# A change to a kernel

A Trainium2 kernel in raw Bass. Each change is traced through the code before it is run; then its result is given, and at the end why.

## The inputs

From the reference program:

~~~python
kernel_name = 'mk_seq_preln_d1_jaxref_r8_fae5c9'
_drawn_inputs = setup_inputs
def setup_inputs(seed: int=0):
    np.random.seed(seed)
    _w = jnp.asarray
    def _L0_attn_setup():
        import math
        import jax, jax.numpy as jnp
        import numpy as np
        B, T, D = (2, 256, 256)
        H = 16
        HD = D // H
        key = jax.random.key(seed)
        k1, k2, k3 = jax.random.split(key, 3)
        x = jax.random.normal(k1, (B, T, D), dtype=jnp.float32)
        w_attn = jax.random.normal(k2, (D, 3 * D), dtype=jnp.float32) * (1.0 / math.sqrt(D))
        w_proj = jax.random.normal(k3, (D, D), dtype=jnp.float32) * (1.0 / math.sqrt(D))
        return {'x': x, 'w_attn': w_attn, 'w_proj': w_proj}
    _L0_attn_in = _L0_attn_setup()
    def _L0_ffn_setup():
        import jax, jax.numpy as jnp
        import numpy as np
        from jax import lax
        H = 256
        I = 128
        E = 32
        K = 4
        SH_I = 256
        EPS = 1e-06
        def _rmsnorm(x, w, eps=EPS):
            var = jnp.mean(jnp.square(x.astype(jnp.float32)), axis=-1, keepdims=True)
            return (x * lax.rsqrt(var + eps)).astype(x.dtype) * w
        key = jax.random.key(seed)
        ks = jax.random.split(key, 8)
        s = lambda d: 1.0 / np.sqrt(d)
        return {'x': jax.random.normal(ks[0], (2, 256, H), jnp.float32), 'norm_w': jnp.ones((H,), jnp.float32), 'router_w': jax.random.normal(ks[1], (E, H), jnp.float32) * s(H), 'w1': jax.random.normal(ks[2], (E, H, 2 * I), jnp.float32) * s(H), 'w2': jax.random.normal(ks[3], (E, I, H), jnp.float32) * s(I), 'sg': jax.random.normal(ks[4], (H, SH_I), jnp.float32) * s(H), 'su': jax.random.normal(ks[5], (H, SH_I), jnp.float32) * s(H), 'sd': jax.random.normal(ks[6], (SH_I, H), jnp.float32) * s(SH_I)}
    _L0_ffn_in = _L0_ffn_setup()
    _d = {'L0_attn_x': _L0_attn_in['x'], 'L0_attn_w_attn': _L0_attn_in['w_attn'], 'L0_attn_w_proj': _L0_attn_in['w_proj'], 'L0_ffn_norm_w': _L0_ffn_in['norm_w'], 'L0_ffn_router_w': _L0_ffn_in['router_w'], 'L0_ffn_w1': _L0_ffn_in['w1'], 'L0_ffn_w2': _L0_ffn_in['w2'], 'L0_ffn_sg': _L0_ffn_in['sg'], 'L0_ffn_su': _L0_ffn_in['su'], 'L0_ffn_sd': _L0_ffn_in['sd']}
    _x0 = _d['L0_attn_x']
    _d['L0_attn_x'] = jax.random.normal(jax.random.fold_in(jax.random.key(seed), 1), (1, 1024, 256), dtype=_x0.dtype)
    del _x0
    return _d
def setup_inputs(seed=0):
    import zlib
    import numpy as np
    out = dict(_drawn_inputs(seed))
    spreads = {'L0_ffn_norm_w': (1.0, 0.2)}
    factors = {}
    for name, (base, spread) in spreads.items():
        noise = np.random.default_rng([zlib.crc32(name.encode()), seed]).standard_normal(out[name].shape)
        drawn = base * np.exp(spread * noise) if base else spread * noise
        out[name] = jnp.asarray(drawn.astype(out[name].dtype))
    for name, factor in factors.items():
        out[name] = (out[name] * factor).astype(out[name].dtype)
    return out
~~~

## The kernel

This version passes the check below. Parts that the changes do not touch are left out, as marked.

~~~python
from contextlib import ExitStack
import concourse.bass as bass
from concourse import mybir
F32 = mybir.dt.float32
F32R = mybir.dt.float32r
BF16 = mybir.dt.bfloat16
I32 = mybir.dt.int32
U32 = mybir.dt.uint32
ALU = mybir.AluOpType
ACT = mybir.ActivationFunctionType
X = mybir.AxisListType.X
P = 128
T, D = 1024, 256
TILES = T // P
DC = D // P
HEADS, HD = 16, 16
QK_SCALE = HD ** -0.5
PARTS = 6
ROWS = 2 + PARTS * HD
VW = HD + 1
EXPERTS, TOPK, INNER = 32, 4, 128
MAX_BLOCKS = (T * TOPK + EXPERTS * (P - 1)) // P
SLOTS = MAX_BLOCKS * P
REGION = T + P
ZERO_ROW = EXPERTS * REGION
PAD_TILE = TILES - 2
RING = 4
OFF_PAD = 5
P_RING = 4
EPS_LN, EPS_RMS = 1e-5, 1e-6
NEG = -1e30
def max_units():
    units, first, last = [], [], []
    for i in range(TILES):
        first.append(len(units))
        width = (i + 1) * P
        w0 = min(width, 512)
        per = 512 // w0
        for a in range(0, HEADS, per):
            units.append((i, list(range(a, a + per)), 0, w0, 0, width <= 512))
# ... lines 41 to 47 left out
def prob_units():
    units, first = [], []
    for i in range(TILES):
        first.append(len(units))
        per = 2 if i < 4 else 1
        for h in range(0, HEADS, per):
            units.append((i, list(range(h, h + per))))
    return units, first
def layer(nc, x, w_attn, w_proj, norm_w, router_w, w1, w2, sg, su, sd, out):
    A_UNITS, A_FIRST, A_LAST = max_units()
    B_UNITS, B_FIRST = prob_units()
    NB = len(B_UNITS)
    STEPS = NB + 10
# ... lines 61 to 102 left out
    with ctx:
# ... lines 104 to 106 left out
        def sb(name, shape, dt, at=None):
            size = int(mybir.dt.size(dt))
            for n in shape[1:]:
                size *= n
            if at is None:
                at = cursor[0]
                cursor[0] += size + (-size) % 64
                assert cursor[0] <= end, (name, cursor[0], end)
            return nc.alloc_sbuf_tensor_at(name, shape, dt, offset=at)
        KB = 1024
# ... lines 117 to 146 left out
        pos_onehot = sb("pos_onehot", [P, TILES * TOPK, P], BF16, st_at)
        block_onehot = sb("block_onehot", [P, TILES * TOPK, MAX_BLOCKS], BF16, st_at + 8 * KB)
        block_row = sb("block_row", [P, 2, TILES * TOPK, MAX_BLOCKS], BF16, feat_at)
# ... lines 150 to 175 left out
        powers = sb("powers", [P, 16], F32)
        iota_row = sb("iota_row", [P, P], F32)
        iota_e, iota_b = iota_row[:, 0:EXPERTS], iota_row[0:1, 0:MAX_BLOCKS]
        partition = sb("partition", [P, 1], F32)
        spare_row = sb("spare_row", [P, MAX_BLOCKS], F32)
        row_base = sb("row_base", [P, TILES * TOPK], F32)
        stats = sb("stats", [P, TILES, 6], F32)
        mean_var = sb("mean_var", [P, TILES, 2], F32)
# ... lines 184 to 197 left out
        top_d = sb("top_d", [P, TILES, TOPK], F32)
        top_e = sb("top_e", [P, TILES, TOPK], F32)
        top_sum = sb("top_sum", [P, TILES], F32)
        top_w = sb("top_w", [P, TILES, TOPK], F32)
        small_at = [k_at + 28 * KB]
        def small(name, shape, dt):
            at = small_at[0]
            small_at[0] += shape[1] * 4 + (-shape[1] * 4) % 64
            assert small_at[0] <= k_at + 32 * KB
            return sb(name, shape, dt, at)
        count_i = small("count_i", [P, 2 * EXPERTS], I32)
        nblk, nblk_end = small("nblk", [P, EXPERTS], F32), small("nblk_end", [P, EXPERTS], F32)
        nblk_start = small("nblk_start", [P, EXPERTS], F32)
        below, below_rows = small("below", [P, EXPERTS], F32), small("below_rows", [P, EXPERTS], F32)
        rows_less = small("rows_less", [P, EXPERTS], F32)
        block_cols = small("block_cols", [P, 4], F32)
        w_off = small("w_off", [1, OFF_PAD + MAX_BLOCKS + RING], I32)
        x_row = small("x_row", [1, 1 + MAX_BLOCKS + 2 * RING], I32)
        place, place_f = small("place", [P, 2 * TILES * TOPK], I32), small("place_f", [P, 2 * TILES * TOPK], F32)
        pair_first = small("pair_first", [P, TILES * TOPK], F32)
        unused = small("unused", [P, MAX_BLOCKS], F32)
        region_base = sb("region_base", [P, EXPERTS], F32)
        slot_i = sb("slot_i", [P, TILES * TOPK], I32)
        row_i = sb("row_i", [P, MAX_BLOCKS], I32)
        xs_dram = nc.dram_tensor("xs_dram", [ZERO_ROW + P, D], F32).ap()
        pair_dram = nc.dram_tensor("pair_dram", [T * TOPK + SLOTS, D], F32).ap()
        ps = ctx.enter_context(nc.psum_tensor("ps", [P, 8, 512], F32))
        def sem(name):
            return ctx.enter_context(nc.semaphore(name))
        x_loaded = [sem(f"x_loaded{n}") for n in range(4)]
        wa_loaded, wp_loaded, router_loaded = sem("wa_loaded"), sem("wp_loaded"), sem("router_loaded")
# ... lines 229 to 231 left out
        pool_step, dve_step = sem("pool_step"), sem("dve_step")
# ... lines 233 to 236 left out
        a_ready, rest_ready = sem("a_ready"), sem("rest_ready")
        b_ready, c_ready, copies_ready, v_ready = sem("b_ready"), sem("c_ready"), sem("copies_ready"), sem("v_ready")
        stacked = [sem("stacked0"), sem("stacked1")]
        stack_ready = [sem("stack_ready_act"), sem("stack_ready_dve")]
        rows_scored, row_maxed, max_joined = sem("rows_scored"), sem("row_maxed"), sem("max_joined")
        max_placed = [sem("max_placed0"), sem("max_placed1")]
        scored, exped, masked, summed = sem("scored"), sem("exped"), sem("masked"), sem("summed")
        sums_cleared, o_copied = sem("sums_cleared"), sem("o_copied")
        misc_made, misc_used = sem("misc_made"), sem("misc_used")
        var_ready, rstd2_ready, h_ready = sem("var_ready"), sem("rstd2_ready"), sem("h_ready")
        base_ready, top_ready, top_exped = sem("base_ready"), sem("top_ready"), sem("top_exped")
        chosen_ready, ranked, slots_ready = sem("chosen_ready"), sem("ranked"), sem("slots_ready")
        offsets_ready, places_ready, places_scaled = sem("offsets_ready"), sem("places_ready"), sem("places_scaled")
        rows_found, rows_ready = sem("rows_found"), sem("rows_ready")
        shared_up, shared_silu, shared_ready = sem("shared_up"), sem("shared_silu"), sem("shared_ready")
        shared_down, shared_added = sem("shared_down"), sem("shared_added")
        scattered, pads_ready, padded = sem("scattered"), sem("pads_ready"), sem("padded")
        cols_ready, cols_turned = sem("cols_ready"), sem("cols_turned")
        xs_loaded = [sem(f"xs_loaded{r}") for r in range(RING)]
        ys_stored = [sem(f"ys_stored{r}") for r in range(RING)]
        xs_turned, xs_ready, gate_up = sem("xs_turned"), sem("xs_ready"), sem("gate_up")
        silu_ready, act_ready, act_turned = sem("silu_ready"), sem("act_ready"), sem("act_turned")
        act_feat_ready, down, ys_ready = sem("act_feat_ready"), sem("down"), sem("ys_ready")
        row_gathered = [sem(f"row_gathered{t}") for t in range(TILES)]
        combined, stored = sem("combined"), sem("stored")
        x_d = x.rearrange("a (t p) d -> p (a t) d", p=P)
        out_d = out.rearrange("a (t p) d -> p (a t) d", p=P)
        def part(j, heads, n, count=1, step=1):
            v = qk_tok[:, j % 2, heads, 2:ROWS].rearrange("p h (s d) -> p h s d", s=PARTS)
            return v[:, :, n:n + (count - 1) * step + 1:step, :]
        queries, keys = slice(0, HEADS), slice(HEADS, 2 * HEADS)
        def over_blocks(engine, step):
            head = 2 * RING - 1
            turns = (MAX_BLOCKS - RING - head) // RING
            for b in range(head):
                step(b, b, b % RING, b // RING)
            with engine.Fori(0, turns) as it:
                for n in range(head, head + RING):
                    step(it * RING + n, n, n % RING, it + n // RING)
            for b in range(head + turns * RING, MAX_BLOCKS + 2):
                step(b, b, b % RING, b // RING)
        block = ctx.enter_context(nc.Block())
        @block.sync
        def _(sp):
# ... lines 281 to 284 left out
            sp.dma_start(wp_sb[:, :, :], w_proj.rearrange("(c p) n -> p c n", p=P)).then_inc(wp_loaded, 16)
            sp.dma_start(nw_sb[:, :], norm_w.rearrange("(a n) -> a n", a=1).broadcast_to([P, D])).then_inc(nw_loaded, 16)
            for dst, src in ((sg_sb, sg), (su_sb, su), (sd_sb, sd)):
                sp.dma_start(dst[:, :, :], src.rearrange("(c p) n -> p c n", p=P)).then_inc(shared_loaded, 16)
# ... lines 289 to 301 left out
            for g in range(0, EXPERTS, 8):
                sp.load(pads, pad_i[0:1, g:g + 8])
                for n in range(8):
                    row = sp.snap(pads[n], min_val=0, max_val=ZERO_ROW - 2 * P)
                    sp.dma_start(xs_dram[bass.ds(row, 2 * P), :].rearrange("(k p) d -> p k d", p=P),
                                 zeros[:, :].unsqueeze(1).broadcast_to([P, 2, D])).then_inc(padded, 16)
            sp.wait_ge(summed, NB)
            sp.dma_start(w2_sb[:, :].rearrange("p (e n) -> p e n", e=EXPERTS),
                         w2.rearrange("e p n -> p e n")).then_inc(w2_loaded, 16)
            rows = [sp.alloc_register(f"row{n}") for n in range(RING)]
            def group(b):
                sp.load(rows, x_row[0:1, bass.ds(b + RING + 1, RING)])
            def load(r, n):
                row = sp.snap(rows[n], min_val=0, max_val=ZERO_ROW)
                sp.dma_start(xs_tok[:, r, :], xs_dram[bass.ds(row, P), :]).then_inc(xs_loaded[r], 16)
            sp.wait_ge(offsets_ready, 2)
            sp.wait_ge(xs_cleared, 16)
            sp.wait_ge(scattered, 16 * TILES * TOPK)
# ... lines 320 to 324 left out
            def step(b, n, r, q):
                g = (r + 1) % RING
                if g == 0:
                    group(b)
                if n + RING < MAX_BLOCKS:
                    sp.wait_ge(xs_turned, b + 1)
                    load(r, g)
            over_blocks(sp, step)
            for r in range(RING):
                sp.wait_ge(ys_stored[r], 16 * len(range(r, MAX_BLOCKS, RING)))
            for t in range(TILES):
                sp.dma_start(gathered[:, TOPK * t:TOPK * (t + 1), :],
# ... lines 337 to 343 left out
        def _(pool):
            steps = [0]
            def link(ins):
                steps[0] += 1
                ins.then_inc(pool_step, 1)
                pool.wait_ge(pool_step, steps[0])
# ... lines 350 to 370 left out
            for g in range(2):
                pool.wait_ge(stats_ready, g + 1)
                pool.tensor_tensor(rstd[:, 4 * g:4 * g + 4], var_eps[:, 4 * g:4 * g + 4], powers[:, 0:4],
                                   ALU.pow).then_inc(rstd_ready, 1)
            both = slice(0, 2 * HEADS)
            for j in range(TILES):
                pool.wait_ge(rest_ready, 2 * (j + 1))
                pool.tensor_copy(part(j, both, 4), rest[:, j % 2, :, :].unsqueeze(2)).then_inc(b_ready, 1)
                pool.wait_ge(b_ready, j + 1)
                pool.tensor_copy(part(j, queries, 3), part(j, queries, 4))
                pool.tensor_copy(part(j, keys, 2), part(j, keys, 4)).then_inc(copies_ready, 1)
            def mask(u):
                i, heads = B_UNITS[u]
                pool.wait_ge(exped, u + 1)
                v = probs[:, u % P_RING, :].rearrange("p (a q) -> p a q", a=2 if len(heads) == 2 else 1)
                v = v[:, :, i * P:(i + 1) * P]
                pool.affine_select(out=v, in_=v, compare_op=ALU.is_ge, fill=0.0, base=0,
                                   pattern=[[0, len(heads)], [1, P]], channel_multiplier=-1).then_inc(masked, 1)
            for u in range(STEPS):
                if u < NB:
                    mask(u)
                for what, i in pool_at[u]:
# ... lines 393 to 398 left out
                                                    h_tok[:, i, :], None).then_inc(scattered, 16)
                        continue
                    pool.wait_ge(var_ready, i + 1)
                    pool.tensor_tensor(rstd2[:, i % 2, :], var_args[:, i % 2, :], powers[:, 0:2],
                                       ALU.pow).then_inc(rstd2_ready, 1)
                    pool.wait_ge(rstd2_ready, i + 1)
                    link(pool.tensor_scalar(ln2[:, :], x_sb[:, i, :], mean_var2[:, i % 2, 0:1], rstd2[:, i % 2, 0:1],
                                            ALU.subtract, ALU.mult))
                    pool.wait_ge(h_ready, i + 1)
                    pool.tensor_tensor(base[:, i, :], x_sb[:, i, :], ln2[:, :], ALU.add).then_inc(base_ready, 1)
                    if i + 1 < TILES:
                        pool.wait_ge(base_ready, i + 1)
            pool.wait_ge(rows_ready, 1)
            for b in range(MAX_BLOCKS):
                pool.wait_ge(ys_ready, b + 1)
                pool.indirect_dma_start(pair_dram, bass.IndirectOffsetOnAxis(row_i[:, b:b + 1], 0),
                                        ys_sb[:, b % RING, :], None).then_inc(ys_stored[b % RING], 16)
        @block.tensor
        def _(pe):
            pe.wait_ge(consts, 1)
            pe.wait_ge(router_loaded, 16)
            for c in range(DC):
                last = pe.transpose(ps[:, 7, c * EXPERTS:(c + 1) * EXPERTS], router_sb[:, c * P:(c + 1) * P],
                                    ident[0:EXPERTS, 0:EXPERTS])
            last.then_inc(router_turned, 1)
            def turn_xn(j):
                pe.wait_ge(xn_ready, j + 1)
                if j >= 2:
                    pe.wait_ge(xn_feat_ready, j - 1)
                for c in range(DC):
                    last = pe.transpose(ps[:, j % 2, c * P:(c + 1) * P], xn[:, j, c * P:(c + 1) * P], ident[:, :])
                last.then_inc(xn_turned, 1)
# ... lines 431 to 443 left out
            def stack(j):
                pe.wait_ge(copies_ready, j + 1)
                pe.wait_ge(c_ready, 2 * (j + 1))
                for g in range(4):
                    n = 2 * j + g // 2
                    if n:
                        pe.wait_ge(stack_ready[g % 2], n)
                    bank = ps[0:ROWS, 6 + g % 2, :].bitcast(BF16)
                    for h in range(8):
                        last = pe.transpose(bank[:, h * P:(h + 1) * P], qk_tok[:, j % 2, 8 * g + h, :], ident_b[:, :])
                    last.then_inc(stacked[g % 2], 1)
# ... lines 455 to 468 left out
            def score_rows(a):
                i, heads, k0, kw, part, diagonal = A_UNITS[a]
                if a >= 2:
                    pe.wait_ge(row_maxed, a - 1)
                for n, h in enumerate(heads):
                    last = pe.matmul(ps[:, a % 2, n * kw:(n + 1) * kw], q_stack[0:ROWS, h, i * P:(i + 1) * P],
                                     k_stack[0:ROWS, h, k0:k0 + kw], start=True, stop=not diagonal)
                    if diagonal:
                        last = pe.matmul(ps[:, a % 2, (n + 1) * kw - P:(n + 1) * kw], ident_b[:, :], future_b[:, :],
                                         start=False, stop=True)
                last.then_inc(rows_scored, 1)
            def turn_max(i):
                if i >= 4:
                    pe.wait_ge(max_joined, i - 3)
                else:
                    pe.wait_ge(row_maxed, A_LAST[i] + 1)
                return pe.transpose(ps[0:HEADS, 7, 0:P], row_max[:, 0, i, :], ident[:, :])
# ... lines 486 to 518 left out
            def job(what, i):
# ... lines 520 to 552 left out
                last.then_inc(misc_made, 1)
            def up(n, half):
                chunk, inner = n // 2, n % 2
                if (n, half) == (0, 0):
                    pe.wait_ge(shared_loaded, 48)
                    pe.wait_ge(row_maxed, len(A_UNITS))
                    pe.wait_ge(exped, NB)
                if n >= 2:
                    pe.wait_ge(shared_ready, n - 1)
                w = (sg_sb, su_sb)[half]
                for c in range(DC):
                    last = pe.matmul(ps[:, 2 * (n % 2) + half, :], w[:, c, inner * P:(inner + 1) * P],
                                     h_feat[:, c, chunk * 512:(chunk + 1) * 512], start=(c == 0), stop=(c == DC - 1))
                if half:
                    last.then_inc(shared_up, 1)
            def shared_out(t):
                if t % 4 == 0:
                    pe.wait_ge(shared_ready, 2 * (t // 4) + 2)
                if t >= 2:
                    pe.wait_ge(shared_added, t - 1)
                for c in range(2):
                    last = pe.matmul(ps[:, (6, 4)[t % 2], 0:D], shared_act[:, c, t * P:(t + 1) * P],
                                     sd_sb[:, c, :], start=(c == 0), stop=(c == 1))
                last.then_inc(shared_down, 1)
# ... lines 577 to 594 left out
            shared_out(0)
            shared_out(1)
            up(2, 0)
            up(2, 1)
            pe.wait_ge(cols_ready, 2)
            for n in range(2):
                last = pe.transpose(ps[0:1, 7, n * P:(n + 1) * P], block_cols[:, n:n + 1], ident[:, :])
            last.then_inc(cols_turned, 1)
            up(3, 0)
            up(3, 1)
            for t in range(2, TILES):
                shared_out(t)
            table = ps[:, 5, 0:MAX_BLOCKS]
            pe.wait_ge(places_ready, 3)
            pe.wait_ge(places_scaled, 1)
            for n in range(TILES * TOPK):
                for half in range(2):
                    last = pe.matmul(table, pos_onehot[:, n, :], block_row[:, half, n, :], start=(n + half == 0),
                                     stop=(n + half == TILES * TOPK))
            last.then_inc(rows_found, 1)
            pe.wait_ge(w1_loaded, 16 * DC)
            pe.wait_ge(w2_loaded, 16)
            pe.wait_ge(offsets_ready, 2)
            pe.wait_ge(shared_ready, 4)
            def turn_x(b, n, r, q):
                pe.wait_ge(xs_loaded[r], 16 * q + 16)
                for c in range(DC):
                    last = pe.transpose(ps[:, 2 + n % 2, c * P:(c + 1) * P], xs_tok[:, r, c * P:(c + 1) * P], ident[:, :])
                last.then_inc(xs_turned, 1)
            offsets = [pe.alloc_register(f"offset{n}") for n in range(2 * RING)]
            def group(b):
                pe.load(offsets, w_off[0:1, bass.ds(b - RING + OFF_PAD, 2 * RING)])
            def offset(back):
                return pe.snap(offsets[RING + back], min_val=0, max_val=(EXPERTS - 1) * D)
            def step(b, n, r, q):
                g = (r - (RING - 1)) % RING
                if g == 0:
                    group(b)
                if n < MAX_BLOCKS:
                    at = offset(g)
                    pe.wait_ge(xs_ready, b + 1)
                    for c in range(DC):
                        last = pe.matmul(ps[:, n % 2, 0:D], xs_feat[:, r, c, :], w1_sb[:, bass.ds(at + c * EXPERTS * D, D)],
                                         start=(c == 0), stop=(c == DC - 1))
                    last.then_inc(gate_up, 1)
                if 1 <= n <= MAX_BLOCKS:
                    pe.wait_ge(act_ready, b)
                    pe.transpose(ps[:, 4 + (n - 1) % 2, 0:P], act_sb[:, (r - 1) % RING, :], ident[:, :]).then_inc(act_turned, 1)
                if n + 2 < MAX_BLOCKS:
                    turn_x(b + 2, n + 2, (r + 2) % RING, q + int(r >= RING - 2))
                if n >= 2:
                    at = offset(g - 2)
                    pe.wait_ge(act_feat_ready, b - 1)
                    pe.matmul(ps[:, 6 + n % 2, 0:D], act_feat[:, (r - 2) % RING, :], w2_sb[:, bass.ds(at, D)],
                              start=True, stop=True).then_inc(down, 1)
            turn_x(0, 0, 0, 0)
            turn_x(1, 1, 1, 0)
            group(-1)
            over_blocks(pe, step)
        @block.scalar
        def _(act):
            act.wait_ge(router_turned, 1)
            act.activation(router_feat[:, :, :].rearrange("p c e -> p (c e)"), ps[:, 7, 0:DC * EXPERTS],
                           ACT.Copy).then_inc(router_ready, 1)
            def turn_xn_copy(j):
                act.wait_ge(xn_turned, j + 1)
                act.activation(xn_feat[:, :, j * P:(j + 1) * P],
                               ps[:, j % 2, 0:D].rearrange("p (c q) -> p c q", c=DC), ACT.Copy).then_inc(xn_feat_ready, 1)
            turn_xn_copy(0)
            for j in range(TILES + 1):
                if j + 1 < TILES:
                    turn_xn_copy(j + 1)
                if j < TILES:
# ... lines 668 to 670 left out
                    if j >= 2:
                        act.wait_ge(stacked[1], 2 * (j - 1))
                    for heads, first, step, scale in ((queries, 0, 1, QK_SCALE), (keys, 1, 2, 1.0)):
                        act.activation(part(j, heads, first, 3, step),
                                       ps[:, 2 + j % 2, heads.start * HD:heads.stop * HD].rearrange(
                                           "p (h d) -> p h d", d=HD).unsqueeze(2).broadcast_to([P, HEADS, 3, HD]),
                                       ACT.Copy, scale=scale).then_inc(a_ready, 1)
                if j:
                    for g, dst in enumerate((q_stack, k_stack)):
                        act.wait_ge(stacked[0], 2 * (j - 1) + g + 1)
                        act.activation(dst[0:ROWS, 0:8, (j - 1) * P:j * P],
                                       ps[0:ROWS, 6, :].bitcast(BF16).rearrange("p (h q) -> p h q", h=8),
                                       ACT.Copy).then_inc(stack_ready[0], 1)
            def exp(u):
                i, heads = B_UNITS[u]
# ... lines 686 to 697 left out
            def job(what, i):
                act.wait_ge(misc_made, turn[what.replace("copy", "turn"), i] + 1)
                dst = y_feat[:, :, :] if what == "y_copy" else h_feat[:, :, i * P:(i + 1) * P]
                act.activation(dst, ps[:, 7, 0:D].rearrange("p (c q) -> p c q", c=DC), ACT.Copy).then_inc(misc_used, 1)
            def silu(n):
                chunk, inner = n // 2, n % 2
                act.wait_ge(shared_up, n + 1)
                act.activation(shared_sig[:, inner, chunk * 512:(chunk + 1) * 512], ps[:, 2 * (n % 2), :],
                               ACT.Silu).then_inc(shared_silu, 1)
            for u in range(STEPS):
                for i in act_first[u]:
                    act.wait_ge(summed, B_FIRST[i + 1] if i + 1 < TILES else NB)
                    if i:
                        act.wait_ge(misc_made, turn["o_turn", i - 1] + 1)
                    act.activation(o_sb[:, :, :].rearrange("p g q -> p (g q)"), ps[:, 6, :], ACT.Copy).then_inc(o_copied, 1)
                if u < NB:
                    exp(u)
                for what, i in act_at[u]:
                    job(what, i)
                if u in act_fill:
                    silu(act_fill[u])
            act.wait_ge(top_ready, TILES)
            act.activation(top_e[:, :, :], top_d[:, :, :], ACT.Exp).then_inc(top_exped, 1)
            silu(2)
            silu(3)
            act.wait_ge(places_ready, 2)
            act.activation(block_row[:, 1, :, :], block_onehot[:, :, :], ACT.Copy, scale=partition[:, 0:1]).then_inc(places_scaled, 1)
            def step(b, n, r, q):
                if n < MAX_BLOCKS:
                    act.wait_ge(gate_up, b + 1)
                    act.activation(silu_sb[:, r, :], ps[:, n % 2, 0:P], ACT.Silu).then_inc(silu_ready, 1)
                if n + 2 < MAX_BLOCKS:
                    turn_x_copy(b + 2, n + 2, (r + 2) % RING)
            def turn_x_copy(b, n, r):
                act.wait_ge(xs_turned, b + 1)
                act.activation(xs_feat[:, r, :, :].rearrange("p c q -> p (c q)"), ps[:, 2 + n % 2, 0:D],
                               ACT.Copy).then_inc(xs_ready, 1)
            turn_x_copy(0, 0, 0)
            turn_x_copy(1, 1, 1)
            over_blocks(act, step)
        @block.vector
        def _(dve):
            steps = [0]
            def link(ins):
                steps[0] += 1
                ins.then_inc(dve_step, 1)
                dve.wait_ge(dve_step, steps[0])
            def note(ins):
                steps[0] += 1
                ins.then_inc(dve_step, 1)
            note(dve.memset(qk_tok[:, :, 0:HEADS, 0:2], 0.0))
            dve.memset(qk_tok[:, :, HEADS:2 * HEADS, 0:2], 1.0).then_inc(stack_consts, 1)
            for g in range(2):
                for j in range(4 * g, 4 * g + 4):
                    dve.wait_ge(x_loaded[j // 2], 16)
                    note(dve.bn_stats(stats[:, j, :], x_sb[:, j, :]))
                dve.wait_ge(dve_step, steps[0])
                for j in range(4 * g, 4 * g + 4):
                    note(dve.bn_aggr(mean_var[:, j, :], stats[:, j, :]))
                dve.wait_ge(dve_step, steps[0])
                dve.tensor_scalar(var_eps[:, 4 * g:4 * g + 4], mean_var[:, 4 * g:4 * g + 4, 1], EPS_LN, None,
                                  ALU.add).then_inc(stats_ready, 1)
            def normalise(j):
                dve.wait_ge(rstd_ready, j // 4 + 1)
                dve.tensor_scalar(xn[:, j, :], x_sb[:, j, :], mean_var[:, j, 0:1], rstd[:, j:j + 1],
                                  ALU.subtract, ALU.mult).then_inc(xn_ready, 1)
            normalise(0)
            normalise(1)
            for j in range(TILES + 1):
                if j + 2 < TILES:
                    normalise(j + 2)
                if j < TILES:
# ... lines 770 to 772 left out
                    for heads, scale in ((queries, QK_SCALE), (keys, 1.0)):
                        dve.scalar_tensor_tensor(out=rest[:, j % 2, heads, :],
                                                 in0=ps[:, 2 + j % 2, heads.start * HD:heads.stop * HD].rearrange(
                                                     "p (h d) -> p h d", d=HD), scalar=scale,
                                                 in1=qk_tok[:, j % 2, heads, 2 + HD:2 + 2 * HD],
                                                 op0=ALU.mult, op1=ALU.subtract).then_inc(rest_ready, 1)
                    dve.wait_ge(v_made, j + 1)
                    if j == 0:
# ... lines 781 to 799 left out
            def maximum(a):
                i, heads, k0, kw, part, _ = A_UNITS[a]
                dve.wait_ge(rows_scored, a + 1)
                dve.tensor_reduce(row_max[:, part, i, heads[0]:heads[-1] + 1],
                                  ps[:, a % 2, 0:len(heads) * kw].rearrange("p (h k) -> p h k", h=len(heads)),
                                  X, ALU.max).then_inc(row_maxed, 1)
            def job(what, i):
# ... lines 807 to 818 left out
                elif what == "norm":
# ... lines 820 to 824 left out
                    dve.tensor_tensor(y_tok[:, :].rearrange("p (h d) -> p h d", h=HEADS), sums[:, :, 0:HD],
                                      denom[:, :].unsqueeze(2).broadcast_to([P, HEADS, HD]), ALU.mult).then_inc(misc_used, 1)
                elif what == "residual":
                    dve.wait_ge(misc_made, turn["proj", i] + 1)
# ... lines 829 to 838 left out
                    dve.scalar_tensor_tensor(out=var_args[:, i % 2, 1:2], in0=var_args[:, i % 2, 0:1], scalar=EPS_RMS,
                                             in1=var, op0=ALU.mult, op1=ALU.add).then_inc(var_ready, 1)
                elif what == "h":
                    dve.wait_ge(rstd2_ready, i + 1)
                    link(dve.tensor_scalar(h_raw[:, :], x_sb[:, i, :], mean_var2[:, i % 2, 0:1], rstd2[:, i % 2, 1:2],
                                           ALU.subtract, ALU.mult))
                    if i == 0:
                        dve.wait_ge(nw_loaded, 16)
                    dve.tensor_tensor(h_tok[:, i, :], h_raw[:, :], nw_sb[:, :], ALU.mult).then_inc(h_ready, 1)
                    dve.wait_ge(h_ready, i + 1)
                elif what == "top":
# ... lines 850 to 860 left out
                    with nc.allow_low_precision(reason="a token chooses an expert once or not: 0 or 1"):
                        dve.tensor_reduce(chosen[:, i, :], onehot[:, i, :, :].rearrange("p k e -> p e k"),
                                          X, ALU.add).then_inc(chosen_ready, 1)
                elif what == "slot":
                    dve.wait_ge(misc_made, turn["rank", i] + 1)
                    if i == PAD_TILE:
                        dve.tensor_tensor(pad_i[:, :], ps[0:1, 7, EXPERTS:2 * EXPERTS], region_base[0:1, :],
                                          ALU.add).then_inc(pads_ready, 1)
                    dve.tensor_tensor(slot_te[:, :], ps[:, 7, 0:EXPERTS], region_base[:, :], ALU.add).then_inc(misc_used, 1)
                    dve.wait_ge(misc_used, turn["rank", i] + 1)
                    link(dve.tensor_tensor(slot_of[:, :, :], onehot[:, i, :, :],
                                           slot_te[:, :].unsqueeze(1).broadcast_to([P, TOPK, EXPERTS]), ALU.mult))
                    link(dve.tensor_reduce(slot_f[:, i, :], slot_of[:, :, :], X, ALU.add))
                    dve.tensor_copy(slot_i[:, TOPK * i:TOPK * (i + 1)], slot_f[:, i, :]).then_inc(slots_ready, 1)
            def shared(n):
                chunk, inner = n // 2, n % 2
                cols = slice(chunk * 512, (chunk + 1) * 512)
                dve.wait_ge(shared_silu, n + 1)
                dve.tensor_tensor(shared_act[:, inner, cols], shared_sig[:, inner, cols], ps[:, 2 * (n % 2) + 1, :],
                                  ALU.mult).then_inc(shared_ready, 1)
            for a in range(A_LAST[0] + 1):
                maximum(a)
# ... lines 883 to 885 left out
            for u in range(STEPS):
# ... lines 887 to 891 left out
                if u in dve_fill:
                    shared(dve_fill[u])
            dve.wait_ge(misc_made, turn["rank", TILES - 1] + 1)
            counts = ps[:, 7, EXPERTS:2 * EXPERTS]
            link(dve.tensor_scalar(count_i[:, 0:EXPERTS], counts, float(P - 1), None, ALU.add))
            link(dve.tensor_scalar(count_i[:, EXPERTS:], count_i[:, 0:EXPERTS], 7, None, ALU.arith_shift_right))
            link(dve.tensor_copy(nblk[:, :], count_i[:, EXPERTS:]))
            note(dve.tensor_scalar(rows_less[:, :], nblk[:, :], -float(P), float(REGION), ALU.mult, ALU.add))
            link(dve.tensor_tensor_scan(nblk_end[:, :], nblk[:, :], zeros[:, 0:EXPERTS], 0.0, ALU.add, ALU.add))
            note(dve.tensor_tensor(nblk_start[:, :], nblk_end[:, :], nblk[:, :], ALU.subtract))
            link(dve.tensor_scalar(below[:, :], nblk_end[:, :], partition[:, 0:1], None, ALU.is_le))
            note(dve.tensor_reduce(block_cols[:, 2:3], below[:, :], X, ALU.add))
            link(dve.tensor_tensor(below_rows[:, :], below[:, :], rows_less[:, :], ALU.mult))
            link(dve.tensor_reduce(block_cols[:, 3:4], below_rows[:, :], X, ALU.add))
            dve.tensor_scalar(block_cols[:, 0:1], block_cols[:, 2:3], float(EXPERTS - 1), float(D), ALU.min,
                              ALU.mult).then_inc(cols_ready, 1)
            link(dve.scalar_tensor_tensor(out=block_cols[:, 3:4], in0=partition[:, :], scalar=float(P),
                                          in1=block_cols[:, 3:4], op0=ALU.mult, op1=ALU.add))
            dve.tensor_scalar(block_cols[:, 1:2], block_cols[:, 3:4], float(ZERO_ROW), None, ALU.min).then_inc(cols_ready, 1)
            note(dve.memset(w_off[:, :], 0))
            link(dve.memset(x_row[:, :], 0))
            def add_shared(t):
                dve.wait_ge(shared_down, t + 1)
                dve.wait_ge(base_ready, t + 1)
                dve.tensor_tensor(base[:, t, :], base[:, t, :], ps[:, (6, 4)[t % 2], 0:D],
                                  ALU.add).then_inc(shared_added, 1)
            add_shared(0)
            add_shared(1)
            dve.wait_ge(cols_turned, 1)
            dve.tensor_copy(w_off[:, OFF_PAD:OFF_PAD + MAX_BLOCKS], ps[0:1, 7, 0:MAX_BLOCKS]).then_inc(offsets_ready, 1)
            dve.tensor_copy(x_row[:, 1:1 + MAX_BLOCKS], ps[0:1, 7, P:P + MAX_BLOCKS]).then_inc(offsets_ready, 1)
            shared(2)
            shared(3)
            for t in range(2, TILES):
                add_shared(t)
            pairs = TILES * TOPK
            note(dve.tensor_scalar(place[:, 0:pairs], slot_i[:, :], P - 1, None, ALU.bitwise_and))
            note(dve.tensor_scalar(place[:, pairs:], slot_i[:, :], 7, None, ALU.arith_shift_right))
            link(dve.scalar_tensor_tensor(out=nblk_start[:, :], in0=region_base[:, :], scalar=-1.0 / P,
                                          in1=nblk_start[:, :], op0=ALU.mult, op1=ALU.add))
            note(dve.tensor_copy(place_f[:, :], place[:, :]))
            link(dve.tensor_tensor(pair_start[:, :, :], onehot[:, :, :, :].rearrange("p t k e -> p (t k) e"),
                                   nblk_start[:, :].unsqueeze(1).broadcast_to([P, pairs, EXPERTS]), ALU.mult))
            link(dve.tensor_reduce(pair_first[:, :], pair_start[:, :, :], X, ALU.add))
            link(dve.tensor_tensor(place_f[:, pairs:], place_f[:, pairs:], pair_first[:, :], ALU.add))
            dve.tensor_tensor(pos_onehot[:, :, :], iota_row[:, :].unsqueeze(1).broadcast_to([P, pairs, P]),
                              place_f[:, 0:pairs].unsqueeze(2).broadcast_to([P, pairs, P]),
                              ALU.is_equal).then_inc(places_ready, 1)
            dve.tensor_tensor(block_onehot[:, :, :],
                              iota_row[:, 0:MAX_BLOCKS].unsqueeze(1).broadcast_to([P, pairs, MAX_BLOCKS]),
                              place_f[:, pairs:].unsqueeze(2).broadcast_to([P, pairs, MAX_BLOCKS]),
                              ALU.is_equal).then_inc(places_ready, 1)
            dve.wait_ge(places_ready, 2)
            dve.tensor_tensor(block_row[:, 0, :, :], block_onehot[:, :, :],
                              row_base[:, :].unsqueeze(2).broadcast_to([P, pairs, MAX_BLOCKS]),
                              ALU.mult).then_inc(places_ready, 1)
            dve.wait_ge(top_exped, 1)
            link(dve.tensor_reduce(top_sum[:, :], top_e[:, :, :], X, ALU.add))
            link(dve.reciprocal(top_sum[:, :], top_sum[:, :]))
            note(dve.tensor_tensor(top_w[:, :, :], top_e[:, :, :],
                                   top_sum[:, :].unsqueeze(2).broadcast_to([P, TILES, TOPK]), ALU.mult))
            dve.wait_ge(rows_found, 1)
            table = ps[:, 5, 0:MAX_BLOCKS]
            link(dve.scalar_tensor_tensor(out=unused[:, :], in0=table, scalar=float(P), in1=spare_row[:, :],
                                          op0=ALU.is_lt, op1=ALU.mult))
            dve.scalar_tensor_tensor(out=row_i[:, :], in0=table, scalar=-float(P), in1=unused[:, :],
                                     op0=ALU.add, op1=ALU.add).then_inc(rows_ready, 1)
            def step(b, n, r, q):
                if 1 <= n <= MAX_BLOCKS:
                    dve.wait_ge(act_turned, b)
                    dve.tensor_copy(act_feat[:, (r - 1) % RING, :], ps[:, 4 + (n - 1) % 2, 0:P]).then_inc(act_feat_ready, 1)
                if n < MAX_BLOCKS:
                    dve.wait_ge(silu_ready, b + 1)
                    dve.tensor_tensor(act_sb[:, r, :], silu_sb[:, r, :], ps[:, n % 2, P:2 * P], ALU.mult).then_inc(act_ready, 1)
                if n >= 2:
                    r2 = (r - 2) % RING
                    dve.wait_ge(down, b - 1)
                    if n - 2 >= RING:
                        dve.wait_ge(ys_stored[r2], 16 * (q if r >= 2 else q - 1))
                    dve.tensor_copy(ys_sb[:, r2, :], ps[:, 6 + n % 2, 0:D]).then_inc(ys_ready, 1)
            over_blocks(dve, step)
            for t in range(TILES):
                dve.wait_ge(row_gathered[t], 16)
                for k in range(TOPK):
                    ins = dve.scalar_tensor_tensor(out=base[:, t, :], in0=gathered[:, TOPK * t + k, :],
                                                   scalar=top_w[:, t, k:k + 1], in1=base[:, t, :],
                                                   op0=ALU.mult, op1=ALU.add)
                    if k < TOPK - 1:
                        link(ins)
                    else:
                        ins.then_inc(combined, 1)
_INS = ["L0_attn_x", "L0_attn_w_attn", "L0_attn_w_proj", "L0_ffn_norm_w", "L0_ffn_router_w", "L0_ffn_w1",
        "L0_ffn_w2", "L0_ffn_sg", "L0_ffn_su", "L0_ffn_sd"]
def kernel(**inputs):
# ... lines 986 to 991 left out
    for name in _INS:
        a = _np.ascontiguousarray(inputs[name])
        arrays[f"in_{name}"] = a
        args.append(nc.dram_tensor(f"in_{name}", a.shape, _mybir.dt.from_np(a.dtype), kind="ExternalInput").ap())
    args.append(nc.dram_tensor("out_x", (1, T, D), F32, kind="ExternalOutput").ap())
# ... lines 997 to 1000 left out
~~~

## The check

Each version is built for the chip and then run in the instruction-level simulator with its race detector on. The run must end, and the outputs must be finite and agree with the reference within bounds. A version can fail by a data race, a semaphore race, a deadlock, NaN or inf, wrong values, a read of memory that it has not written, or a refusal by the build. The simulator fills memory that was never written with NaN and refuses most reads of bytes that still belong to an earlier tile.

## Change 1, to the kernel above

~~~diff
--- before.py
+++ after.py
@@ -25,6 +25,7 @@
 ZERO_ROW = EXPERTS * REGION
 PAD_TILE = TILES - 2
 RING = 4
+TABLE_STEP = 2
 OFF_PAD = 5
 P_RING = 4
 EPS_LN, EPS_RMS = 1e-5, 1e-6
@@ -213,7 +214,9 @@
         block_cols = small("block_cols", [P, 4], F32)
         w_off = small("w_off", [1, OFF_PAD + MAX_BLOCKS + RING], I32)
         x_row = small("x_row", [1, 1 + MAX_BLOCKS + 2 * RING], I32)
-        place, place_f = small("place", [P, 2 * TILES * TOPK], I32), small("place_f", [P, 2 * TILES * TOPK], F32)
+        place = small("place", [P, 2 * TILES * TOPK], I32)
+        place_b, block_b = small("place_b", [P, TILES * TOPK], BF16), small("block_b", [P, TILES * TOPK], BF16)
+        iota_row_b = small("iota_row_b", [P, P], BF16)
         pair_first = small("pair_first", [P, TILES * TOPK], F32)
         unused = small("unused", [P, MAX_BLOCKS], F32)
         region_base = sb("region_base", [P, EXPERTS], F32)
@@ -246,7 +249,8 @@
         var_ready, rstd2_ready, h_ready = sem("var_ready"), sem("rstd2_ready"), sem("h_ready")
         base_ready, top_ready, top_exped = sem("base_ready"), sem("top_ready"), sem("top_exped")
         chosen_ready, ranked, slots_ready = sem("chosen_ready"), sem("ranked"), sem("slots_ready")
-        offsets_ready, places_ready, places_scaled = sem("offsets_ready"), sem("places_ready"), sem("places_scaled")
+        offsets_ready, places_ready = sem("offsets_ready"), sem("places_ready")
+        places_scaled = [sem("rows_scaled"), sem("places_scaled")]
         rows_found, rows_ready = sem("rows_found"), sem("rows_ready")
         shared_up, shared_silu, shared_ready = sem("shared_up"), sem("shared_silu"), sem("shared_ready")
         shared_down, shared_added = sem("shared_down"), sem("shared_added")
@@ -408,6 +412,11 @@
                     pool.tensor_tensor(base[:, i, :], x_sb[:, i, :], ln2[:, :], ALU.add).then_inc(base_ready, 1)
                     if i + 1 < TILES:
                         pool.wait_ge(base_ready, i + 1)
+            pool.wait_ge(places_ready, 1)
+            pool.wait_ge(shared_up, 4)
+            pool.tensor_tensor(block_row[:, 0, :, :], block_onehot[:, :, :],
+                               row_base[:, :].unsqueeze(2).broadcast_to([P, TILES * TOPK, MAX_BLOCKS]),
+                               ALU.mult).then_inc(places_scaled[0], 1)
             pool.wait_ge(rows_ready, 1)
             for b in range(MAX_BLOCKS):
                 pool.wait_ge(ys_ready, b + 1)
@@ -604,14 +613,17 @@
             up(3, 1)
             for t in range(2, TILES):
                 shared_out(t)
-            table = ps[:, 5, 0:MAX_BLOCKS]
-            pe.wait_ge(places_ready, 3)
-            pe.wait_ge(places_scaled, 1)
-            for n in range(TILES * TOPK):
-                for half in range(2):
-                    last = pe.matmul(table, pos_onehot[:, n, :], block_row[:, half, n, :], start=(n + half == 0),
-                                     stop=(n + half == TILES * TOPK))
-            last.then_inc(rows_found, 1)
+            def fill_table():
+                table = ps[:, 5, 0:MAX_BLOCKS]
+                pe.wait_ge(act_feat_ready, TABLE_STEP)
+                pe.wait_ge(places_ready, 5)
+                pe.wait_ge(places_scaled[0], 1)
+                pe.wait_ge(places_scaled[1], 1)
+                for n in range(TILES * TOPK):
+                    for half in range(2):
+                        last = pe.matmul(table, pos_onehot[:, n, :], block_row[:, half, n, :], start=(n + half == 0),
+                                         stop=(n + half == TILES * TOPK))
+                last.then_inc(rows_found, 1)
             pe.wait_ge(w1_loaded, 16 * DC)
             pe.wait_ge(w2_loaded, 16)
             pe.wait_ge(offsets_ready, 2)
@@ -647,6 +659,8 @@
                     pe.wait_ge(act_feat_ready, b - 1)
                     pe.matmul(ps[:, 6 + n % 2, 0:D], act_feat[:, (r - 2) % RING, :], w2_sb[:, bass.ds(at, D)],
                               start=True, stop=True).then_inc(down, 1)
+                if n == TABLE_STEP:
+                    fill_table()
             turn_x(0, 0, 0, 0)
             turn_x(1, 1, 1, 0)
             group(-1)
@@ -720,8 +734,8 @@
             act.activation(top_e[:, :, :], top_d[:, :, :], ACT.Exp).then_inc(top_exped, 1)
             silu(2)
             silu(3)
-            act.wait_ge(places_ready, 2)
-            act.activation(block_row[:, 1, :, :], block_onehot[:, :, :], ACT.Copy, scale=partition[:, 0:1]).then_inc(places_scaled, 1)
+            act.wait_ge(places_ready, 1)
+            act.activation(block_row[:, 1, :, :], block_onehot[:, :, :], ACT.Copy, scale=partition[:, 0:1]).then_inc(places_scaled[1], 1)
             def step(b, n, r, q):
                 if n < MAX_BLOCKS:
                     act.wait_ge(gate_up, b + 1)
@@ -920,46 +934,42 @@
             dve.wait_ge(cols_turned, 1)
             dve.tensor_copy(w_off[:, OFF_PAD:OFF_PAD + MAX_BLOCKS], ps[0:1, 7, 0:MAX_BLOCKS]).then_inc(offsets_ready, 1)
             dve.tensor_copy(x_row[:, 1:1 + MAX_BLOCKS], ps[0:1, 7, P:P + MAX_BLOCKS]).then_inc(offsets_ready, 1)
-            shared(2)
-            shared(3)
-            for t in range(2, TILES):
-                add_shared(t)
             pairs = TILES * TOPK
+            note(dve.tensor_copy(iota_row_b[:, :], iota_row[:, :]))
             note(dve.tensor_scalar(place[:, 0:pairs], slot_i[:, :], P - 1, None, ALU.bitwise_and))
             note(dve.tensor_scalar(place[:, pairs:], slot_i[:, :], 7, None, ALU.arith_shift_right))
             link(dve.scalar_tensor_tensor(out=nblk_start[:, :], in0=region_base[:, :], scalar=-1.0 / P,
                                           in1=nblk_start[:, :], op0=ALU.mult, op1=ALU.add))
-            note(dve.tensor_copy(place_f[:, :], place[:, :]))
+            note(dve.tensor_copy(place_b[:, :], place[:, 0:pairs]))
             link(dve.tensor_tensor(pair_start[:, :, :], onehot[:, :, :, :].rearrange("p t k e -> p (t k) e"),
                                    nblk_start[:, :].unsqueeze(1).broadcast_to([P, pairs, EXPERTS]), ALU.mult))
+            shared(2)
             link(dve.tensor_reduce(pair_first[:, :], pair_start[:, :, :], X, ALU.add))
-            link(dve.tensor_tensor(place_f[:, pairs:], place_f[:, pairs:], pair_first[:, :], ALU.add))
-            dve.tensor_tensor(pos_onehot[:, :, :], iota_row[:, :].unsqueeze(1).broadcast_to([P, pairs, P]),
-                              place_f[:, 0:pairs].unsqueeze(2).broadcast_to([P, pairs, P]),
+            link(dve.tensor_tensor(block_b[:, :], place[:, pairs:], pair_first[:, :], ALU.add))
+            dve.tensor_tensor(block_onehot[:, :, :],
+                              iota_row_b[:, 0:MAX_BLOCKS].unsqueeze(1).broadcast_to([P, pairs, MAX_BLOCKS]),
+                              block_b[:, :].unsqueeze(2).broadcast_to([P, pairs, MAX_BLOCKS]),
                               ALU.is_equal).then_inc(places_ready, 1)
-            dve.tensor_tensor(block_onehot[:, :, :],
-                              iota_row[:, 0:MAX_BLOCKS].unsqueeze(1).broadcast_to([P, pairs, MAX_BLOCKS]),
-                              place_f[:, pairs:].unsqueeze(2).broadcast_to([P, pairs, MAX_BLOCKS]),
-                              ALU.is_equal).then_inc(places_ready, 1)
-            dve.wait_ge(places_ready, 2)
-            dve.tensor_tensor(block_row[:, 0, :, :], block_onehot[:, :, :],
-                              row_base[:, :].unsqueeze(2).broadcast_to([P, pairs, MAX_BLOCKS]),
-                              ALU.mult).then_inc(places_ready, 1)
-            dve.wait_ge(top_exped, 1)
-            link(dve.tensor_reduce(top_sum[:, :], top_e[:, :, :], X, ALU.add))
-            link(dve.reciprocal(top_sum[:, :], top_sum[:, :]))
-            note(dve.tensor_tensor(top_w[:, :, :], top_e[:, :, :],
-                                   top_sum[:, :].unsqueeze(2).broadcast_to([P, TILES, TOPK]), ALU.mult))
-            dve.wait_ge(rows_found, 1)
-            table = ps[:, 5, 0:MAX_BLOCKS]
-            link(dve.scalar_tensor_tensor(out=unused[:, :], in0=table, scalar=float(P), in1=spare_row[:, :],
-                                          op0=ALU.is_lt, op1=ALU.mult))
-            dve.scalar_tensor_tensor(out=row_i[:, :], in0=table, scalar=-float(P), in1=unused[:, :],
-                                     op0=ALU.add, op1=ALU.add).then_inc(rows_ready, 1)
+            shared(3)
+            for t in range(2, TILES):
+                add_shared(t)
+                if t < TILES - 2:
+                    some = slice((t - 2) * (pairs // 4), (t - 1) * (pairs // 4))
+                    dve.tensor_tensor(pos_onehot[:, some, :],
+                                      iota_row_b[:, :].unsqueeze(1).broadcast_to([P, pairs // 4, P]),
+                                      place_b[:, some].unsqueeze(2).broadcast_to([P, pairs // 4, P]),
+                                      ALU.is_equal).then_inc(places_ready, 1)
             def step(b, n, r, q):
                 if 1 <= n <= MAX_BLOCKS:
                     dve.wait_ge(act_turned, b)
                     dve.tensor_copy(act_feat[:, (r - 1) % RING, :], ps[:, 4 + (n - 1) % 2, 0:P]).then_inc(act_feat_ready, 1)
+                if n == TABLE_STEP + 1:
+                    dve.wait_ge(rows_found, 1)
+                    table = ps[:, 5, 0:MAX_BLOCKS]
+                    link(dve.scalar_tensor_tensor(out=unused[:, :], in0=table, scalar=float(P), in1=spare_row[:, :],
+                                                  op0=ALU.is_lt, op1=ALU.mult))
+                    dve.scalar_tensor_tensor(out=row_i[:, :], in0=table, scalar=-float(P), in1=unused[:, :],
+                                             op0=ALU.add, op1=ALU.add).then_inc(rows_ready, 1)
                 if n < MAX_BLOCKS:
                     dve.wait_ge(silu_ready, b + 1)
                     dve.tensor_tensor(act_sb[:, r, :], silu_sb[:, r, :], ps[:, n % 2, P:2 * P], ALU.mult).then_inc(act_ready, 1)
@@ -970,6 +980,11 @@
                         dve.wait_ge(ys_stored[r2], 16 * (q if r >= 2 else q - 1))
                     dve.tensor_copy(ys_sb[:, r2, :], ps[:, 6 + n % 2, 0:D]).then_inc(ys_ready, 1)
             over_blocks(dve, step)
+            dve.wait_ge(top_exped, 1)
+            link(dve.tensor_reduce(top_sum[:, :], top_e[:, :, :], X, ALU.add))
+            link(dve.reciprocal(top_sum[:, :], top_sum[:, :]))
+            link(dve.tensor_tensor(top_w[:, :, :], top_e[:, :, :],
+                                   top_sum[:, :].unsqueeze(2).broadcast_to([P, TILES, TOPK]), ALU.mult))
             for t in range(TILES):
                 dve.wait_ge(row_gathered[t], 16)
                 for k in range(TOPK):
~~~

### Trace

1. The diff, in order.
   - New constant `TABLE_STEP = 2`.
   - `small` area: `place_f` goes; `place_b`, `block_b`, `iota_row_b` (BF16) arrive.
   - `places_scaled` becomes two semaphores.
   - Pool gains the `block_row[:, 0]` product.
   - PE: the table matmuls (bank 5) move into `fill_table`, called in step 2 of the block loop.
   - ACT waits `places_ready` 1 and increments `places_scaled[1]`.
   - DVE: place arithmetic moves before `shared(2)`, `pos_onehot` is written in four slices, the `row_i` computation moves into step 3, and the `top_w` work moves after the loop.

2. Space in `small`. MAX_BLOCKS = (4096 + 4064) // 128 = 63. Each item takes shape[1] * 4 bytes rounded to 64. count_i 256, nblk/nblk_end/nblk_start 384, below/below_rows 256, rows_less 128, block_cols 64, w_off (72 words) 320, x_row (72 words) 320, place 256, place_b 128, block_b 128, iota_row_b 512, pair_first 128, unused 256. Total 3136, under 4096. The assertion holds, and BF16 tensors need only half of what they reserve.

3. Are the BF16 values exact? `iota_row_b` holds 0..127 and `place_b` holds slot & 127; both fit in 8 significant bits. `block_b` adds an int32 and an fp32 operand. The Trainium skill's VectorE page says compute is fp32 internally with integers converted, so only the result is rounded, and a block number of 0..62 is exact. `pair_first` stays F32, so its possibly large negative value is not rounded. The equality tests keep their results.

4. Local DVE ordering.
   - `place` halves are notes; the following `link` on `nblk_start` waits for the cumulative count, so `place_b` reads finished data.
   - `place_b` is a note, and the `link` on `pair_start` covers it.
   - `pair_first` and `block_b` are links, so `block_onehot` sees both, and `iota_row_b` too.
   - Slices of `pos_onehot` for t = 2, 3, 4, 5 are 0:8, 8:16, 16:24, 24:32; all 32 pairs are written.
   - `places_ready` goes 1 for `block_onehot`, then 2..5. One engine increments it, and `pe.wait_ge(places_ready, 5)` is the full total.

5. Does Pool or ACT write `block_row` too early? It sits at `feat_at`, where `h_feat` presumably lives and where `up(3)` reads. Pool waits `shared_up` 4, incremented by the last matmul of `up(3, 1)`. ACT has passed `silu(3)`, which waits for the same value. Both wait `places_ready` 1, which is now the `block_onehot` increment. The halves written are disjoint. PE waits both `places_scaled` semaphores before the table. Pool operands are SBUF only, and `row_base` existed before the change. No early write is left here.

6. Could the earlier DVE position hang? `shared(2)` needs `shared_silu` 3, which needs `shared_up` 3 from `up(2, 1)`, issued before PE waits on `cols_ready`. `up(3, *)` needs `shared_ready` 2, already given by the first two units. `shared(3)` needs `shared_silu` 4, from `shared_up` 4. ACT reaches its `places_ready` wait after `silu(3)`, and DVE gives that increment before `shared(3)`. `shared_out(4)` needs `shared_ready` 4, given before the add loop. `add_shared` needs `base_ready`, all of which Pool gives before its new wait. No cycle.

7. Bank 5 at the head of the loop. PE step 1 turns act 0 into bank 4; step 2 turns act 1 into bank 4 + 1 = 5. Can the table overwrite act 1 before it is copied? `fill_table` waits `act_feat_ready` 2, and the second increment is DVE step 2's copy from bank 5. PE step 2 has already issued that transpose, so DVE can reach it. The first table matmul has `start=True`, clearing the bits of bank 5, and no other write enters bank 5 until the last matmul (n = 31, half = 1).

8. Release of bank 5. DVE step 3 copies act 2 from bank 4, which PE step 3 writes after the table, then waits `rows_found` 1 and reads bank 5 twice. PE's next writer is step 4, turning act 3 into bank 5 after `act_ready` 4. That increment belongs to DVE step 3's `act_sb` product, issued after both table reads. Does a later increment cover an unwaited earlier read, the one producing `row_i`? The Trainium skill's PSUM page gives VectorE a strict FIFO queue, and its VectorE page says the next op does not start until the pipe empties. The PSUM read is therefore over before the product completes.

9. Other banks in the loop. Banks 0 to 3 were used by `up`; PE waits `shared_ready` 4 before `turn_x`. Bank 4 is read by `add_shared(7)`; PE step 1 writes it after `act_ready` 1, from DVE step 0, later in the queue. Bank 6 was read by `add_shared(6)` and is rewritten at step 2, later still.

10. Loop shape. over_blocks has head 7, turns (63 - 4 - 7) // 4 = 13, and a tail of n = 59..64. Inside the hardware loop n is 7..10, so `n == 2` and `n == 3` match only once, in the unrolled head. A middle trip such as n = 8 has neither block, so the `link` count never sits in a repeated body.

11. Could `rows_ready` come too late? Pool's scatter waits it before b = 0. DVE first waits `ys_stored` at n = 6, value 16, while `rows_ready` is incremented at n = 3. Steps 2 and 3 write `ys_sb` slots 0 and 1 with no store wait. At n = 6 Pool has `row_i` and `ys_ready` 1. The final trips keep their old counts, since no `ys_ready` increment changed.

12. `top_w` after the loop. `top_exped` is reached by ACT before `silu(2)`. The chain reduce, reciprocal, product is linked throughout, and the product is linked before the combine reads `top_w` as a pointer scalar. The top tensors have allocations of their own.

13. Aliases remain. Blocks 0..2 now run before the table reads `pos_onehot` and `block_row`, and `pair_start` is written before `up(3)` surely ended. The addresses of `pair_start`, `xs_feat`, `silu_sb`, `act_sb` and `shared_act` are in left-out lines, so an overlap there cannot be judged.

14. Weighing. Printed lines show no fault. The riskiest new access is the table in bank 5 amid the act transposes; `pe.wait_ge(act_feat_ready, TABLE_STEP)` closes its entry and `act_ready` 4 its exit. The residual risk is a hidden overlap, which could appear as a data race. The forecast is a pass.

Verdict before the run: it passes the check (chance of passing: 77 in 100).

### Result

The version passed the check.

## Why change 1 passed

A near version failed with a data race:

~~~text
RaceCondition: Single-core race (core 0)
READ(top_w_123) without proper synchronization with prior op WRITE(top_w_123) which is DVE instruction #654, but this READ is only synchronized with DVE instructions through #653.
Prior Instruction I-5892 : DVE TensorTensor wait:S[dve_step]>=137 out=[dt.float32@top_w_123_set:[[32, 128], [1, 32]]] in=[dt.float32@top_e_121_set:[[32, 128], [1, 32]], dt.float32@top_sum_122_set:[[8, 128], [1, 8], [0, 4]]] op=AluOpType.mult  update:S[dve_step]++1
[cut]
~~~

From that version to this one:

~~~diff
--- before.py
+++ after.py
@@ -984,5 +984,5 @@
             link(dve.tensor_reduce(top_sum[:, :], top_e[:, :, :], X, ALU.add))
             link(dve.reciprocal(top_sum[:, :], top_sum[:, :]))
-            note(dve.tensor_tensor(top_w[:, :, :], top_e[:, :, :],
+            link(dve.tensor_tensor(top_w[:, :, :], top_e[:, :, :],
                                    top_sum[:, :].unsqueeze(2).broadcast_to([P, TILES, TOPK]), ALU.mult))
             for t in range(TILES):
~~~

The easiest break is the moved softmax tail. In the kernel before the change, `top_w` was written under `note(...)`, and the later `link(...)` on `unused` waited for the cumulative `dve_step` count, which covered it. Here the block stands after `over_blocks(dve, step)`, directly before the combine. The first `scalar_tensor_tensor` there reads `scalar=top_w[:, t, k:k + 1]` after waiting only `row_gathered[t]`, which says nothing about `top_w`.

The line that keeps it right is `link(dve.tensor_tensor(top_w[:, :, :], ...`, which increments `dve_step` and waits for the total. The near version had `note` on that line, so the write, I-5892, incremented `dve_step` with no wait after it. The message says this: `top_w` is written by DVE instruction #654, and the read is synchronized only through #653. The rule comes from the message: a DVE read must be synchronized with DVE instructions through the write it reads, by a wait that covers that write or an explicit drain. The VectorE page agrees for trn2, measuring a `[P,1]` scalar from the previous op as stale without a semaphore. This pair on a chip was not run.

The bank 5 table is the other risk. `pe.wait_ge(act_feat_ready, TABLE_STEP)` admits it after act 1 is copied, `rows_found` orders the reads, and the `act_ready` value of 4 precedes the next transpose into that bank.

The trace in hindsight. The forecast was right. Step 12 reached the deciding line: the product is linked before the combine. Steps 7 and 8 closed bank 5.
Step 1 is false in "DVE place arithmetic moves before `shared(2)`": the `pair_first` reduce and the `block_b` add stand after it.
Step 8 leans on "the next op does not start until the pipe empties"; the same page adds that an op that is not held starts earlier, so only the strict FIFO remains as support.
Recounted and holding: 3136 bytes, 63 blocks, 13 turns, tail 59..64, `places_ready` 5, first store wait 16.
Step 5 guessed at `h_feat`; step 13 rested on left-out addresses. The pass settles those aliases for the simulator, not the chip.

To carry over. When a block whose last write is only counted, not waited for, moves in front of its reader on the Vector engine, check which later wait covered that write before and whether one still stands between write and read.
